# A change to a kernel

A Trainium2 kernel in Tile. Each change is traced through the code before it is run; then its result is given, and at the end why.

## The inputs

From the reference program:

~~~python
kernel_name = 'mk_macaron_d2_jaxref_r8_5292e3'
~~~

The reference program's inputs, by name, type and shape:

~~~text
L0_attn_x: float32 [2, 512, 512]
L0_attn_norm_w: float32 [512]
L0_attn_in_proj_w: float32 [18560, 512]
L0_attn_conv_w: float32 [10240, 4]
L0_attn_conv_b: float32 [10240]
L0_attn_dt_bias: float32 [128]
L0_attn_A_log: float32 [128]
L0_attn_Dp: float32 [128]
L0_attn_gnorm_w: float32 [8192]
L0_attn_out_proj_w: float32 [512, 8192]
L0_ffn_w1: int32 [5504, 64]
L0_ffn_s1: float32 [11008]
L0_ffn_w2: int32 [5504, 64]
L0_ffn_s2: float32 [11008]
L0_ffn_w3: int32 [5504, 64]
L0_ffn_s3: float32 [11008]
L1_attn_Wq: float32 [512, 512]
L1_attn_Wk: float32 [128, 512]
L1_attn_Wv: float32 [128, 512]
L1_attn_Wo: float32 [512, 512]
L1_ffn_Wq: float32 [64, 512]
L1_ffn_Wr: float32 [48, 64]
L1_ffn_aux_keys: float32 [128, 64]
L1_ffn_aux_values: float32 [128, 512]
L1_ffn_Wvd: float32 [32, 512]
L1_ffn_Wvu: float32 [512, 32]
L1_ffn_Wu1: float32 [128, 512]
L1_ffn_bu1: float32 [128]
L1_ffn_Wu2: float32 [1, 128]
L1_ffn_bu2: float32 [1]
L1_ffn_gate_w1: float32 []
L1_ffn_gate_bias: float32 []
L1_ffn_log_rel: float32 [128]
~~~

## The kernel

This version passes the check below. Parts that the changes do not touch are left out, as marked.

~~~python
from contextlib import ExitStack, contextmanager
import numpy as np
import concourse.bacc as bacc
import concourse.bass as bass
import concourse.tile as tile
from concourse import mybir
from concourse.bass_utils import run_bass_kernel_spmd as run_spmd
F32 = mybir.dt.float32
BF16 = mybir.dt.bfloat16
F32R = mybir.dt.float32r
I32 = mybir.dt.int32
AF = mybir.ActivationFunctionType
ALU = mybir.AluOpType
AX = mybir.AxisListType
P = 128
NB, S, D = 2, 512, 512
NT = NB * S // P
NC = S // P
KD = D // P
# ... lines 20 to 24 left out
    tiles = [(k[4 * i : 4 * i + 4], [(n, 0, P)]) for n, k in enumerate(kinds) for i in range(2)]
# ... lines 26 to 33 left out
NH, HP, NG = 128, 64, 8
PAIRS = NH // NG // 2
NPT = NH // 2
OT_HID, OT_B, OT_C, OT_DT = NPT, 2 * NPT, 2 * NPT + NG, 2 * NPT + 2 * NG
AH, AKV, HD = 32, 8, 16
BOT, RDIM, NSLOT, VB = 64, 48, 128, 32
BIG = 1e30
class Step:
    def __init__(self, g, b, q):
        self.g, self.b, self.q = g, b, q
        self.ct = g * PAIRS + q
        self.h0 = 2 * self.ct
        self.n = f"{self.ct}_{b}"
    def after(self):
        g, b = divmod(NB * self.g + self.b + 1, NB)
        return (g, b) if g < NG else None
class Memory:
    def __init__(self, k, n, pool, work):
        self.k, self.nc, self.n, self.pool, self.work = k, k.nc, n, pool, work
        self.hT, self.start, self.turn = k.norm_parts(f"m{n}", self.half, lazy=True)
        self.steps = k.norm_steps
        self.mv, self.rstd = k.norm_values
# ... lines 56 to 62 stand in the diff
    def half(self, t, h):
        x = self.k.x[t]
        self.nc.vector.scalar_tensor_tensor(
            out=x, in0=h, scalar=0.5, in1=x, op0=ALU.mult, op1=ALU.add
        )
        return h
    def spread(self):
        nc, n, lv = self.nc, self.n, self.u
# ... lines 71 to 76 stand in the diff
        nc.tensor.matmul(pt, lhsT=self.k.ones, rhs=tot, start=True, stop=True)
        nc.vector.tensor_scalar(
            out=tot, in0=pt, scalar1=1.0 / (NB * S), scalar2=1e-6, op0=ALU.mult, op1=ALU.add
        )
        nc.vector.reciprocal(tot, tot)
        nc.vector.tensor_scalar(
            out=lv, in0=lv, scalar1=tot, scalar2=0.5, op0=ALU.mult, op1=ALU.mult
        )
    def learn(self, b):
        nc, n, m = self.nc, self.n, self.m
        pz = self.k.ps("dd", [P, S], f"pmz{n}_{b}")
        for k in range(KD):
            nc.tensor.matmul(
                pz, lhsT=m["m_wu1"][:, k, :], rhs=self.hT[b][:, k, :],
                start=k == 0, stop=k == KD - 1,
            )
        z, th = self.work("acc", f"mz{n}_{b}"), self.work("th", f"mt{n}_{b}")
        nc.scalar.activation(z, pz, AF.Identity, bias=m["m_cols"][:, 0:1])
        self.th[b] = z, th
    def gelu(self, b):
        nc, (z, th) = self.nc, self.th[b]
        nc.vector.tensor_tensor(out=th, in0=z, in1=z, op=ALU.mult)
        nc.vector.tensor_scalar(
            out=th, in0=th, scalar1=0.044715, scalar2=1.0, op0=ALU.mult, op1=ALU.add
        )
        nc.vector.tensor_tensor(out=th, in0=th, in1=z, op=ALU.mult)
        nc.scalar.activation(th, th, AF.Tanh, scale=float(np.sqrt(2.0 / np.pi)))
    def learned(self, b):
        nc, n, m = self.nc, self.n, self.m
        z, th = self.th.pop(b)
# ... lines 107 to 113 stand in the diff
                start=True, stop=True,
# ... lines 115 to 123 stand in the diff
                start=k == 0, stop=k == KD - 1,
            )
        q = self.q[b] = self.work("q", f"mq{n}_{b}")[:BOT]
# ... lines 127 to 133 stand in the diff
    def score(self, b, c):
        nc, n, m = self.nc, self.n, self.m
        t = b * NC + c
        cs = slice(c * P, (c + 1) * P)
        ps = self.k.ps("y", [P, 2, NSLOT], f"psc{n}_{t}")
        nc.tensor.matmul(ps[:, 0, :], lhsT=self.rq[b][:, cs], rhs=m["rk"], start=True, stop=True)
        nc.tensor.matmul(ps[:, 1, :], lhsT=self.q[b][:, cs], rhs=m["m_keys"], start=True, stop=True)
        sc, at, rest = (
            self.pool.tile([P, NSLOT], F32, tag=x, name=f"{x}{n}_{t}", bufs=1 + (x == "at"))
            for x in ("sc", "at", "rest")
        )
        for i, (dst, size) in enumerate(((sc, RDIM), (at, BOT))):
            nc.vector.scalar_tensor_tensor(
                out=dst, in0=ps[:, i, :], scalar=1.0 / float(np.sqrt(size)), in1=m["rel"],
                op0=ALU.mult, op1=ALU.add,
            )
        top = self.pool.tile([P, 8], F32, tag="top", name=f"top{n}_{t}", bufs=2)
        nc.vector.max(out=top, in_=sc)
        nc.vector.match_replace(out=rest, in_to_replace=top, in_values=sc, imm_value=-3e38)
        nc.vector.tensor_tensor(out=rest, in0=rest, in1=sc, op=ALU.is_equal)
        nc.vector.scalar_tensor_tensor(
            out=at, in0=rest, scalar=-BIG, in1=at, op0=ALU.mult, op1=ALU.add
        )
        nc.vector.tensor_reduce(out=top[:, 0:1], in_=at, axis=AX.X, op=ALU.max, negate=True)
        nc.scalar.activation(
            at, at, AF.Exp, bias=top[:, 0:1], accum_out=self.sums[:, t : t + 1]
        )
        self.at[t] = at
    def weight(self, b, c):
# ... lines 163 to 208 stand in the diff
        nc = self.nc
        self.const = ctx.enter_context(tc.tile_pool(name="const", bufs=1))
        self.xpool = ctx.enter_context(tc.tile_pool(name="xpool", bufs=1))
        self.dram = ctx.enter_context(
            tc.tile_pool(name="scratch", bufs=1, space=bass.MemoryType.DRAM)
        )
        masks = self.const.tile([P, 4, P], F32, name="masks")
        nc.sync.dma_start(out=masks, in_=a["masks"])
        self.ident = masks[:, 0, :]
        self.upper = masks[:, 1, :]
        self.below = masks[:, 2, :]
        self.ones = masks[:, 3, :]
        self.eps = self.const.tile([P, 2], F32, name="eps")
        nc.vector.memset(self.eps[:, 0:1], EPS)
        nc.vector.memset(self.eps[:, 1:2], 4.0 * EPS)
        self.npool = ctx.enter_context(tc.tile_pool(name="npool", bufs=1))
        self.x = [
            self.xpool.tile([P, D], F32, name=f"x{t}", tag=f"x{t}") for t in range(NT)
        ]
        self.normed = None
        self.load(0)
# ... lines 230 to 233 left out
    def ssm_const(self):
# ... lines 235 to 237 left out
        ):
            self.sc = pool
            self.small = pool.tile([P, 80 * 5 + 2 * NPT + KD], F32, name="small")
            self.later = pool.tile([P, S], F32, name="later")
            self.bias = pool.tile([P, 2, NH], F32, name="bias")
# ... lines 243 to 260 left out
    def ps(self, tag, shape, name):
        if tag not in self.psum:
            tag = "s"
        return self.psum[tag].tile(shape, F32, tag=tag, name=name)
# ... lines 265 to 268 left out
    def w2(self, src, name):
        t = self.w2pool.tile([P, D], F32, tag="w2", name=name)
        self.nc.sync.dma_start(out=t, in_=src)
        return t
    def norm_parts(self, tag, each=None, gain=None, lazy=False):
        nc, pool = self.nc, self.npool
        mv = pool.tile([P, NT, 2], F32, tag="mv", name=f"mv_{tag}", bufs=2)
        rstd = pool.tile([P, NT], F32, tag="rstd", name=f"rstd_{tag}", bufs=2)
# ... lines 277 to 284 left out
        def root(t, to):
            nc.scalar.activation(
                rstd[:, t:to], mv[:, t:to, 1], AF.Sqrt, bias=self.eps[:, 0:1]
            )
        def centre(t):
            r = rstd[:, t : t + 1]
            h = pool.tile([P, D], F32, tag="h", name=f"h_{tag}{t}", bufs=3)
            nc.vector.tensor_scalar(
                out=h, in0=self.x[t], scalar1=mv[:, t, 0:1], scalar2=r,
                op0=ALU.subtract, op1=ALU.mult,
            )
            done[t] = h if each is None else each(t, h)
        def start(t):
# ... lines 298 to 300 left out
            nc.vector.reciprocal(r, r)
            centre(t)
        def over(t, to):
            nc.vector.reciprocal(rstd[:, t:to], rstd[:, t:to])
        self.norm_steps = stats, root, over, centre
        def turn(t, bank="tr"):
            h = done.pop(t)
            pt = self.ps(bank, [P, KD, P], f"hps_{tag}{t}")
            for k in range(KD):
                nc.tensor.transpose(pt[:, k, :], h[:, k * P : (k + 1) * P], self.ident)
            c = t % NC
            if hT[t // NC] is None:
                hT[t // NC] = new(t // NC)
            dst = hT[t // NC][:, :, c * P : (c + 1) * P]
            if gain is None:
                nc.scalar.copy(dst, pt)
            else:
                nc.vector.tensor_tensor(
                    out=dst, in0=pt, in1=gain.unsqueeze(2).to_broadcast([P, KD, P]), op=ALU.mult
# ... lines 320 to 335 left out
    def unpack_in(self, pool, which, ht):
# ... lines 337 to 340 left out
        sc = pool.tile([P, KD, P], F32, tag="sc", name=f"sc{which}_{ht}", bufs=3)
        for half in range(2):
            rows = slice(half * 64, half * 64 + 64)
            nc.sync.dma_start(out=wi[rows], in_=q)
            nc.sync.dma_start(out=sc[rows], in_=s[half].partition_broadcast(64))
# ... lines 346 to 349 left out
        nc.vector.tensor_tensor(out=wt, in0=wi, in1=sc, op=ALU.mult)
        return wt
    def unpack_out(self, pool, ht):
        nc = self.nc
        wi = pool.tile([P, D], I32, tag="wi", name=f"wi2_{ht}", bufs=3)
        sc = pool.tile([P, D], F32, tag="sc", name=f"sc2_{ht}", bufs=3)
        nc.sync.dma_start(out=wi, in_=self.a["q2"][ht])
        for qd in range(4):
            rows = slice(qd * 32, qd * 32 + 32)
            nc.sync.dma_start(
                out=sc[rows], in_=self.a["s2"][ht, qd].partition_broadcast(32)
# ... lines 361 to 367 left out
        wt = self.w2pool.tile([P, D], F32, tag="w2", name=f"w2_{ht}")
        nc.vector.tensor_tensor(out=wt, in0=wi, in1=sc, op=ALU.mult)
        return wt
    def ffn_norm(self, n):
        hT, _, turn = self.norm_parts(f"f{n}")
        return hT, self.norm_steps, turn
    def ffn(self, n, then=None, during=None):
# ... lines 375 to 379 left out
        def weight(which, ht):
            if first:
                t = (
                    self.unpack_out(pool, ht)
                    if which == 2
                    else self.unpack_in(pool, which, ht)
                )
                keep = self.dram.tile(
                    list(t.shape), F32, name=f"keep{which}_{ht}", tag=f"k{which}_{ht}"
                )
                keeps.append((keep, t))
                self.kept[which, ht] = keep
                return t
            load = self.w2 if which == 2 else self.w
            return load(self.kept[which, ht], f"wk{which}_{ht}")
# ... lines 395 to 400 left out
        def product(dst, w, x, start=True, stop=True):
            for k in range(2):
                nc.tensor.matmul(
                    dst, lhsT=w[:, k, :], rhs=x[:, k, :],
                    start=start and k == 0, stop=stop and k == 1, skip_group_check=True,
                )
        def sums(ht):
            w1, w3 = weight(1, ht), weight(3, ht)
            lo, hi = slice(0, 2), slice(2, 4)
            if ht:
# ... lines 411 to 414 left out
                tt(s[:, lo], w3[:, lo], w3[:, hi], ALU.add)
                tt(s[:, hi], s[:, lo], w1[:, lo], ALU.subtract)
                tt(u[:, hi], w1[:, lo], w3[:, lo], ALU.subtract)
                tt(u[:, lo], w1[:, hi], s[:, hi], ALU.subtract)
# ... lines 419 to 429 left out
        def gated(g, a):
            th = self.early.tile([P, S], F32, tag="th", name="th", bufs=2)
            nc.scalar.activation(th, a, AF.Tanh, scale=0.5)
            nc.vector.scalar_tensor_tensor(
                out=g, in0=th, scalar=1.0, in1=a, op0=ALU.add, op1=ALU.mult
            )
        def begin(ht):
            w1, w3, s, u = ws[ht]
            g = act[ht]
            x, r2, r7 = st[ht] = tuple(
                self.ps(tag, [P, S], f"f{tag}{n}_{ht}") for tag in ("mm", "dd", "y")
            )
            product(x, w1[:, :2], hT[0][:, :2], stop=False)
            nc.scalar.copy(g[:, 0, :], x)
            product(r2, w1[:, 2:], hT[0][:, 2:])
        def begun(ht):
            g = act[ht]
            tt(g[:, 0, :], st[ht][1], g[:, 0, :], ALU.add)
        def middle(ht):
# ... lines 449 to 451 left out
            product(x, s[:, 2:], T[1], start=False, stop=False)
            nc.scalar.copy(u2, x)
            product(r7, v[:, 2:], T[2], stop=False)
            product(x, s[:, :2], T[0], start=False, stop=False)
            nc.scalar.copy(u4, x)
            gated(act[ht][:, 0, :], act[ht][:, 0, :])
            tt(u4, r7, u4, ALU.add)
            st[ht] = x, r7, u2, u4
        def end(ht):
            w1, w3, s, u = ws.pop(ht)
            x, r7, u2, u4 = st.pop(ht)
            g = act[ht]
            product(x, u[:, :2], hT[1][:, 2:], start=False)
            product(r7, w3[:, 2:], T[3], start=False)
            gated(g[:, 1, :], x)
            tt(g[:, 1, :], g[:, 1, :], u4, ALU.mult)
            tt(u2, r7, u2, ALU.add)
            tt(g[:, 0, :], g[:, 0, :], u2, ALU.mult)
        with tc.tile_pool(name=f"ffn{n}", bufs=2) as pool, self.in_order():
# ... lines 471 to 478 left out
            U = [
                self.early.tile([P, 2, S], F32, tag=x, name=f"U{n}_{x}") for x in ("end", "whole")
# ... lines 481 to 496 left out
            sums(0)
            if first:
                self.load(1)
            p0 = banks(0, "mm" if first else "y", "dd" if first else "y")
            plain(0, 0, 0, *p0)
            if not first:
                plain(0, 0, 1, *p0)
                sums(1)
            for t in range(NC, NT):
# ... lines 506 to 511 left out
            over(NT - 1, NT)
            centre(NT - 1)
            if not first:
                begin(1)
            for t in range(NC + 1, NT):
# ... lines 517 to 521 left out
            p1 = banks(1, "mm", "dd")
            for i in range(2):
                plain(0, 1, i, *p1)
            tt(T[0], hT[1][:, :2], hT[0][:, :2], ALU.subtract)
            tt(T[1], hT[1][:, 2:], T[0], ALU.subtract)
            if first:
                sums(1)
            tt(T[2], hT[1][:, 2:], hT[1][:, :2], ALU.subtract)
            tt(T[3], hT[0][:, 2:], T[1], ALU.subtract)
# ... lines 531 to 533 left out
            w2.append(weight(2, 0))
            for ht in range(1, NHT):
# ... lines 536 to 538 left out
                if ht > 1:
                    end(ht - 1)
                keep()
                if ht + 1 < NHT:
                    sums(ht + 1)
                middle(ht)
                w2.append(weight(2, ht))
            keep()
            end(NHT - 1)
            parts = then() if then is not None else None
            if parts is not None:
                hT, start, turn = parts
            for t in range(NT):
                b, c = divmod(t, NC)
                po = self.ps("mm", [P, D], f"fo{n}_{t}")
                for ht in range(NHT):
                    nc.tensor.matmul(
                        po, lhsT=act[ht][:, b, c * P : (c + 1) * P], rhs=w2[ht],
                        start=ht == 0, stop=ht == NHT - 1,
                    )
                    if parts is not None:
                        during(t, ht, hT)
                if parts is not None and t > 0:
                    turn(t - 1)
                nc.vector.scalar_tensor_tensor(
                    out=self.x[t], in0=po, scalar=0.25, in1=self.x[t],
                    op0=ALU.mult, op1=ALU.add,
                )
                if parts is not None and t < NT - 1:
# ... lines 568 to 572 left out
    def ssm(self, hT, start, turn):
        tc, nc = self.tc, self.nc
        self.hT, self.start, self.turn = hT, start, turn
        with ExitStack() as ctx:
            self.sp = ctx.enter_context(tc.tile_pool(name="ssm", bufs=1))
            ctx.enter_context(self.banks("psum_s", tr=1, po=4, dd=1, mm=1, y=1))
# ... lines 579 to 585 left out
    def ssm_norm(self):
# ... lines 587 to 589 left out
        nc.sync.dma_start(out=self.bias, in_=a["ssm_rows"].partition_broadcast(P))
# ... lines 591 to 596 left out
        ms = self.sc.tile([P, NT], F32, name="ms")
        def each(t, h):
            nc.gpsimd.tensor_tensor(out=self.x[t], in0=self.x[t], in1=h, op=ALU.add)
            sq = self.sc.tile([P, D], F32, tag="sqn", name=f"sqn{t}", bufs=2)
            m = ms[:, t : t + 1]
            nc.scalar.activation(sq, h, AF.Square, accum_out=m)
            nc.scalar.activation(m, m, AF.Sqrt, bias=self.eps[:, 0:1], scale=1.0 / D)
            nc.vector.reciprocal(m, m)
# ... lines 605 to 607 left out
    def dt_z(self, b):
        nc, (z, e, o) = self.nc, self.zeo
        bs = slice(b * NC, (b + 1) * NC)
# ... lines 611 to 617 left out
        nc.vector.tensor_tensor(
            out=z[:, bs, :], in0=pz, in1=self.bias[:, 0:1, :].to_broadcast([P, NC, NH]), op=ALU.add
        )
    def dt_exp(self, b):
        nc, (z, e, o) = self.nc, self.zeo
        bs = slice(b * NC, (b + 1) * NC)
        nc.scalar.activation(e[:, bs, :], z[:, bs, :], AF.Abs)
        nc.scalar.activation(e[:, bs, :], e[:, bs, :], AF.Exp, scale=-1.0)
    def dt_one(self, b):
        nc, (z, e, o) = self.nc, self.zeo
        bs = slice(b * NC, (b + 1) * NC)
        nc.vector.tensor_scalar(
            out=o[:, bs, :], in0=e[:, bs, :], scalar1=1.0, scalar2=None, op0=ALU.add
        )
    def dt_log(self, b):
        nc = self.nc
        bs = slice(b * NC, (b + 1) * NC)
        z, e, o = (v[:, bs, :] for v in self.zeo)
        nc.scalar.activation(self.dt[:, bs, :], o, AF.Ln)
        nc.vector.scalar_tensor_tensor(
            out=e, in0=o, scalar=-1.0, in1=e, op0=ALU.add, op1=ALU.subtract
        )
        nc.scalar.activation(o, self.dt[:, bs, :], AF.Exp, scale=-1.0)
    def dt_rest(self, b):
        nc = self.nc
        bs = slice(b * NC, (b + 1) * NC)
        z, e, o = (v[:, bs, :] for v in self.zeo)
        dt = self.dt[:, bs, :]
        nc.vector.tensor_tensor(out=e, in0=e, in1=o, op=ALU.mult)
        nc.vector.tensor_tensor(out=dt, in0=dt, in1=e, op=ALU.subtract)
    def a_dt(self, b):
        nc = self.nc
        bs = slice(b * NC, (b + 1) * NC)
        z, e, o = (v[:, bs, :] for v in self.zeo)
        dt = self.dt[:, bs, :]
        nc.vector.scalar_tensor_tensor(
            out=dt, in0=z, scalar=0.0, in1=dt, op0=ALU.max, op1=ALU.add
        )
        nc.vector.scalar_tensor_tensor(
            out=e, in0=dt, scalar=-1.0, in1=self.bias[:, 1:2, :].to_broadcast([P, NC, NH]),
            op0=ALU.mult, op1=ALU.mult,
        )
    def decay(self, b, name, tag):
        nc = self.nc
        bs = slice(b * NC, (b + 1) * NC)
        m = {"start": self.upper, "dt_end": self.below, "whole": self.ones}[name]
        pd = self.ps(tag, [P, NC, NH], f"pd_{name}{b}")
        nc.tensor.matmul(pd, lhsT=m, rhs=self.zeo[1][:, bs, :], start=True, stop=True)
        d = self.dec[name][:, bs, :]
        nc.scalar.activation(d, pd, AF.Exp)
        if name == "dt_end":
            nc.vector.tensor_tensor(out=d, in0=d, in1=self.dt[:, bs, :], op=ALU.mult)
    def row(self, b, i, tag):
# ... lines 671 to 673 left out
        pt = self.ps(tag, [P, NC, P], f"rt{i}_{b}")
        for c in range(NC):
            nc.tensor.transpose(pt[:, c, :], v[:, b * NC + c, :], self.ident)
        if b and i:
            to = self.early.tile([P, S], F32, tag="th", name=f"row{i}_{b}", bufs=2)
        else:
            to = to[:, b * NC : (b + 1) * NC, :].rearrange("p c t -> p (c t)")
        nc.vector.tensor_copy(to, pt.rearrange("p c t -> p (c t)"))
        nc.sync.dma_start(out=self.rows[b][:, i, :], in_=to)
    def ssm_setup(self, t, ht, hT):
        nc = self.nc
        if (t, ht) == (NC + 1, 1):
# ... lines 686 to 691 left out
            z, e, o, self.dt, end, whole = (
                self.early.tile([P, NT, NH], F32, tag=x, name=x)
                for x in ("z", "e", "o", "dt", "end", "whole")
            )
            self.zeo = [z, e, o]
            self.dec = {"start": z, "dt_end": end, "whole": whole}
            self.wdt = self.w(self.a["w_in"][OT_DT], "wdt")
            nc.scalar.activation(self.bias[:, 1, :], self.bias[:, 1, :], AF.Exp)
# ... lines 700 to 702 left out
            self.group_b(0, 0, late, "dd")
            self.group_c(0, 0, late, "dd")
            for first, taps, end in late:
                first()
                taps()
                end()
# ... lines 709 to 712 left out
        elif (t, ht) == (NC + 3, 2):
            self.decay(0, "start", "y")
            self.row(0, 0, "tr")
        elif (t, ht) == (NC + 3, 4):
            self.decay(0, "whole", "y")
            self.decay(0, "dt_end", "dd")
        elif (t, ht) == (NC + 3, 6):
            self.row(0, 1, "tr")
    def setup_later(self, n, part):
        for at, f, *args in (
# ... lines 723 to 727 left out
            ((5, 2), self.decay, "start", "tr"),
            ((5, 3), self.row, 0, "tr"),
            ((6, 2), self.row, 1, "tr"),
            ((6, 3), self.decay, "dt_end", "tr"),
            ((7, 2), self.decay, "whole", "tr"),
        ):
            if at == (n, part):
                f(1, *args)
    def project(self, wt, b, name, tag="mm"):
# ... lines 737 to 742 left out
    def first_tap(self, p, ct, name):
        w = self.convw[:, ct, :]
        acc = self.early.tile([P, S], F32, tag="acc", name=f"acc_{name}", bufs=2)
        self.nc.scalar.activation(acc, p, AF.Identity, bias=w[:, 4:5], scale=w[:, 3:4])
        return p, w, acc, name
    def conv_taps(self, p, w, acc, name):
        for s in range(1, 4):
            self.nc.vector.scalar_tensor_tensor(
                out=acc[:, s:], in0=p[:, : S - s], scalar=w[:, 3 - s : 4 - s],
                in1=acc[:, s:], op0=ALU.mult, op1=ALU.add,
            )
        th = self.early.tile([P, S], F32, tag="th", name=f"th_{name}", bufs=2)
        self.nc.scalar.activation(th, acc, AF.Tanh)
        return th
    def silu(self, out, th, acc):
        self.nc.vector.scalar_tensor_tensor(
            out=out, in0=th, scalar=1.0, in1=acc, op0=ALU.add, op1=ALU.mult
# ... lines 760 to 764 left out
    def group_conv(self, g, b, late, tag, name, ot, ct, bufs):
# ... lines 766 to 771 left out
        def taps():
            sh["th" + name] = self.conv_taps(*c)
        def end():
            sh[name] = self.early.tile([P, S], F32, tag=name, name=n, bufs=bufs)
            self.silu(sh[name], sh["th" + name], c[2])
        late.append((first, taps, end))
    def group_b(self, g, b, late, tag="mm"):
        self.group_conv(g, b, late, tag, "BT", OT_B, NPT, 1)
    def group_c(self, g, b, late, tag="mm"):
        self.group_conv(g, b, late, tag, "CT", OT_C, NPT + NG, 2)
    def group_bt(self, g, b):
        nc, sh = self.nc, self.sh[g, b]
        pt = self.ps("tr", [P, NC, P], f"bt{g}_{b}")
        for c in range(NC - 1):
            nc.tensor.transpose(pt[:, c, :], sh["BT"][:, c * P : (c + 1) * P], self.ident)
        sh["Btok"] = self.sp.tile([P, NC - 1, P], F32, tag="Btok", name=f"Btok{g}_{b}", bufs=2)
        nc.scalar.copy(sh["Btok"], pt[:, : NC - 1, :])
    def group_cb(self, g, b, tag="tr"):
# ... lines 790 to 801 left out
    def within(self, cur):
# ... lines 803 to 807 left out
        for i in range(2):
            m = self.sp.tile([P, S], F32, tag="M", name=f"M{cur.n}_{i}", bufs=4)
            self.nc.vector.tensor_tensor_scan(
                out=m, data0=rows[:, i, 0, :], data1=self.later, initial=0.0,
                op0=ALU.add, op1=ALU.mult,
# ... lines 813 to 826 left out
    def gather(self, p2):
        if p2.q == 0:
            self.po = [self.ps("po", [P, D], f"po{p2.n}_{c}") for c in range(NC)]
        for c in range(NC):
            self.nc.tensor.matmul(
                self.po[c], lhsT=p2.yg[:, c * P : (c + 1) * P], rhs=self.wo[p2.ct],
                start=p2.q == 0, stop=p2.q == PAIRS - 1,
            )
    def period(self, n):
        nc, sp, a = self.nc, self.sp, self.a
        at = lambda i: self.steps[i] if 0 <= i < len(self.steps) else None
        cur, p1, p2 = at(n), at(n - 1), at(n - 2)
        late = []
        if p1 is not None:
# ... lines 841 to 843 left out
            nc.scalar.activation(v, p1.pg, AF.Tanh, scale=0.5)
            hc = sp.tile([P, NC, P], F32, tag="hc", name=f"hc{p1.n}", bufs=1)
            dt = self.dt[:, b * NC : b * NC + NC, h0 : h0 + 2]
            nc.vector.tensor_tensor(
                out=hc.rearrange(split, h=2), in0=p1.pt.rearrange(split, h=2),
# ... lines 849 to 851 left out
            for c in range(NC - 1):
                for i in range(2):
                    ch = slice(i * HP, (i + 1) * HP)
                    nc.scalar.mul(
                        hd[:, c, ch], p1.pt[:, c, ch],
# ... lines 857 to 859 left out
        if cur is not None:
# ... lines 861 to 864 left out
            p = self.project(self.gw[OT_HID + cur.ct], b, f"cp_h{cur.n}", "dd")
            after = cur.after()
            if after is not None and q == PAIRS - 3:
                self.group_b(*after, late)
            if after is not None and q == PAIRS - 2:
# ... lines 870 to 876 left out
            if n == 0:
                cur.pg = self.project(self.gw[cur.ct], b, f"pg{cur.n}")
                self.start(NT - 1)
            if n != 1:
                conv = self.first_tap(p, cur.ct, f"h{cur.n}")
            if n == 0 or late:
                th = self.conv_taps(*conv)
            if n == 0:
                self.group_bt(0, 0)
                self.turn(NT - 1, "po")
                self.group_cb(0, 0, "po")
# ... lines 888 to 893 left out
        if p1 is not None:
            pst = self.ps("tr", [P, NC, P], f"st{p1.n}")
# ... lines 896 to 902 left out
            for c in range(1, NC - 1):
                for i in range(2):
                    ch = slice(i * HP, (i + 1) * HP)
                    h = p1.h0 + i
                    nc.vector.scalar_tensor_tensor(
                        out=st[:, c, ch], in0=st[:, c - 1, ch],
                        scalar=self.dec["whole"][:, p1.b * NC + c, h : h + 1],
                        in1=pst[:, c, ch], op0=ALU.mult, op1=ALU.add,
# ... lines 911 to 913 left out
        for one in late:
            one[0]()
        if n == len(self.steps):
            centre(1)
        if p2 is not None:
            if n != len(self.steps):
                self.gather(p2)
            if p2.q == PAIRS - 1:
                pr = self.ps("tr", [P, NC], f"pr{p2.n}")
                for c in range(NC):
                    nc.tensor.matmul(
                        pr[:, c : c + 1], lhsT=p2.ssum[:, c * P : (c + 1) * P],
# ... lines 926 to 928 left out
                nc.scalar.activation(
                    r, pr, AF.Sqrt, bias=self.eps[:, 1:2], scale=1.0 / (PAIRS * P)
                )
                nc.vector.reciprocal(r, r)
        if cur is not None and after is not None:
# ... lines 934 to 937 left out
        if cur is not None:
            if n > 0:
                nc.scalar.activation(cur.M[1], cur.M[1], AF.Exp)
                self.setup_later(n, 1)
                if not late:
                    th = self.conv_taps(*conv)
            for one in late:
                one[1]()
# ... lines 946 to 948 left out
            self.silu(cur.hid, th, conv[2])
        if n == len(self.steps) + 1:
            for c in range(NC):
                x = self.x[p2.b * NC + c]
                nc.vector.scalar_tensor_tensor(
                    out=x, in0=self.po[c], scalar=r[:, c : c + 1], in1=x,
                    op0=ALU.mult, op1=ALU.add,
                )
        elif p2 is not None and p2.q == PAIRS - 1:
            for half in range(2):
                add = self.early.tile([P, 2, D], F32, tag="ez"[half], name=f"add{p2.n}_{half}", bufs=1)
                for i in range(2):
                    c = 2 * half + i
                    nc.scalar.mul(add[:, i, :], self.po[c], r[:, c : c + 1])
                    x = self.x[p2.b * NC + c]
                    nc.gpsimd.tensor_tensor(out=x, in0=x, in1=add[:, i, :], op=ALU.add)
        self.setup_later(n, 2)
        if p1 is not None:
# ... lines 967 to 987 left out
            nc.vector.scalar_tensor_tensor(
                out=p1.yg, in0=p1.hid, scalar=self.skip[:, p1.ct : p1.ct + 1], in1=py,
                op0=ALU.mult, op1=ALU.add,
# ... lines 991 to 995 left out
            else:
                sq = sp.tile([P, S], F32, tag="sq", name=f"sq{p1.n}", bufs=1)
                nc.scalar.activation(sq, p1.yg, AF.Square)
                nc.gpsimd.tensor_tensor(out=self.ssum, in0=self.ssum, in1=sq, op=ALU.add)
# ... lines 1000 to 1004 left out
        for one in late:
            one[2]()
        if n == len(self.steps):
            centre(2)
            turn(0)
            turn(1, "mm")
            centre(3)
        elif n == len(self.steps) + 1:
            self.normed[2](2, "dd")
            self.normed[2](3, "mm")
# ... lines 1015 to 1018 left out
        if cur is not None:
            if n:
                cur.pg = self.project(self.gw[cur.ct], b, f"pg{cur.n}")
            cur.pt = self.ps("tr", [P, NC, P], f"ht{cur.n}")
            for c in range(NC):
                nc.tensor.transpose(
                    cur.pt[:, c, :], cur.hid[:, c * P : (c + 1) * P], self.ident
# ... lines 1026 to 1028 left out
    def memory_setup(self, pool):
        with self.tc.tile_pool(name="mem_made", bufs=1) as made:
            self.memory_constants(pool, made)
    def memory_constants(self, pool, made):
        nc, a = self.nc, self.a
        m = self.m = {}
        for name, shape in (
            ("m_wq", [P, KD, BOT]), ("m_wr", [BOT, RDIM]), ("m_keys", [BOT, NSLOT]),
            ("m_vals", [P, KD, NSLOT]), ("m_wvd", [P, KD, VB]), ("m_wvu", [VB, D]),
            ("m_wu1", [P, KD, P]), ("m_cols", [P, 2]),
        ):
            at = made if name in ("m_vals", "m_wvd", "m_wvu") else pool
            m[name] = at.tile(shape, F32, name=name)
# ... lines 1042 to 1044 left out
        sc = m["sc"] = pool.tile([P, 3], F32, name="m_sc")
        nc.sync.dma_start(out=sc, in_=a["m_sc"].partition_broadcast(P))
        nc.vector.tensor_scalar(out=sc, in0=sc, scalar1=0.5, scalar2=None, op0=ALU.mult)
        p = self.ps("tr", [P, S], "p_rk")
        nc.tensor.matmul(
            p[:RDIM, :NSLOT], lhsT=m["m_wr"], rhs=m["m_keys"], start=True, stop=True
        )
        m["rk"] = pool.tile([RDIM, NSLOT], F32, name="m_rk")
        nc.scalar.copy(m["rk"], p[:RDIM, :NSLOT])
        p = self.ps("tr", [P, S], "p_vd")
        for k in range(KD):
            nc.tensor.matmul(
                p[:VB, :NSLOT], lhsT=m["m_wvd"][:, k, :], rhs=m["m_vals"][:, k, :],
                start=k == 0, stop=k == KD - 1,
            )
        vd = made.tile([VB, NSLOT], F32, name="m_vd")
        nc.scalar.copy(vd, p[:VB, :NSLOT])
        p = self.ps("tr", [P, D], "p_vu")
        nc.tensor.matmul(p, lhsT=vd, rhs=m["m_wvu"], start=True, stop=True)
        m["slots"] = pool.tile([P, D], F32, name="m_slots")
        nc.scalar.copy(m["slots"], p)
    def memory(self, then):
        with self.tc.tile_pool(name="mem0", bufs=1) as pool:
            m = Memory(
                self, 0, pool, lambda tag, name: pool.tile([P, S], F32, tag=tag, name=name, bufs=2)
            )
            for t in range(NT):
# ... lines 1072 to 1077 stand in the diff
                m.query(b)
                m.route(b)
                m.learned(b)
                for c in range(NC):
                    m.score(b, c)
                    m.weight(b, c)
                m.gate(b)
            with self.in_order():
                hT, _, turn = then()
                stats, root, over, centre = self.norm_steps
                for t in range(NT):
                    m.add(t)
                    stats(t)
                    if t % NC == NC - 1:
                        root(t + 1 - NC, t + 1)
                    if t == NC:
                        over(0, NC)
                        for one in range(NC):
                            if one == NC - 1:
                                turn(0)
                            centre(one)
                        for one in range(1, NC):
                            turn(one)
                over(NC, NT)
                for t in range(NC, NT - 1):
                    centre(t)
                return hT, turn, centre
    def begin_last(self, pool):
        pairs = {}
        def work(tag, name):
            if tag == "wT":
                return pool.tile([P, S], F32, name=name)
            if self.tail is not None:
                return self.tail.tile([P, S], F32, name=name)
            if tag in ("acc", "q"):
                pair = self.ap.tile([P, 2, S], F32, tag="r2", name=name, bufs=2)
                pairs["th" if tag == "acc" else "rq"] = pair[:, 1, :]
                return pair[:, 0, :]
            return pairs.pop(tag)
        self.last, self.tail = Memory(self, 1, pool, work), None
    def end_last(self):
        m = self.last
        stats, root, over, centre = m.steps
        with self.in_order():
# ... lines 1122 to 1146 stand in the diff
        self.ws = {t: self.w(a["a_wqk"][t], f"a_wqk{t}") for t in (4, 0, 1, 2, 3)}
        self.rope = pool.tile([P, 4, S], F32, name="rope")
        nc.sync.dma_start(out=self.rope, in_=a["rope"])
        self.future = pool.tile([P, S], F32, name="future")
        nc.sync.dma_start(out=self.future, in_=a["a_future"])
        self.spread = pool.tile([P, 7, P], F32R, name="spread")
        self.pick = pool.tile([P, 8, P], F32R, name="pick")
        nc.gpsimd.dma_start(out=self.spread, in_=a["a_spread"])
        nc.gpsimd.dma_start(out=self.pick, in_=a["a_pick"])
        self.awo = [self.w2(a["a_wo"][k], f"a_wo{k}") for k in range(KD)]
        self.mask = pool.tile([P, 2, P], BF16, name="mask")
        nc.gpsimd.tensor_copy(self.mask[:, 0, :], self.ident)
        nc.gpsimd.tensor_scalar(
            out=self.mask[:, 1, :], in0=self.below, scalar1=-BIG, scalar2=None, op0=ALU.mult
        )
        self.V = [pool.tile([P, NC, AKV, 32], F32, name=f"V{b}") for b in range(NB)]
        for v in self.V:
            nc.gpsimd.memset(v, 0.0)
            nc.gpsimd.memset(v[:, :, :, HD : HD + 1], 1.0)
        self.tops = [pool.tile([P, 4, 32], F32, name=f"top{i}") for i in range(NC)]
        for top in self.tops:
            nc.gpsimd.memset(top, 0.0)
# ... lines 1169 to 1180 left out
    def attend(self, turn, centre):
# ... lines 1182 to 1185 left out
        def measure(n=1):
            for one in ahead[:n]:
                self.maxima(0, 0, *one)
            del ahead[:n]
        for n in range(len(first) + 2):
            if n > 1:
                self.rotated(*first[n - 2])
            p = self.ps("pq", [P, S], f"pqk_{n}") if n < len(first) else None
            rot = self.ps("pq", [P, S], f"prot_{n}") if 0 < n <= len(first) else None
# ... lines 1195 to 1201 left out
            if n == 0:
                centre(NT - 1)
# ... lines 1204 to 1228 left out
        def at(n, f, *args):
            job(*divmod(n, NC), f, *args)
        for c in range(NC):
            at(37 + 2 * c, self.out_turn, 0, c, 0, KD)
            at(38 + 2 * c, self.out_product, 0, c, 0, KD, "s")
            at(38 + 2 * c, stats, c)
            at(46 + c, centre, c)
            at(47 + c, m.turn, c)
            at(56 + 2 * c - (c == 3), m.score, 0, c)
            at(57 + 2 * c - (c == 3), m.weight, 0, c)
        at(45, root, 0, NC)
        jobs[divmod(46, NC)].insert(0, (over, (0, NC)))
        for n, f in ((51, m.learn), (52, m.query), (53, m.gelu), (54, m.route), (55, m.learned)):
            at(n, f, 0)
# ... lines 1243 to 1246 left out
        tiles = [(b, t) for b in range(NB) for t in range(8)]
# ... lines 1248 to 1254 left out
        for n, (b, t, j) in enumerate(steps):
            to = tiles[n // NC + 1] if n // NC + 1 < len(tiles) else None
            for one in order[j]:
                if one == "weights":
                    self.weights_of(b, t, j)
                elif one == "weigh":
                    if n:
                        self.weigh(*steps[n - 1])
                elif one == "normalise":
                    if n:
                        self.normalise(*tiles[n // NC - 1])
                elif to:
                    self.maxima(*to, *one)
# ... lines 1268 to 1274 left out
        pt = self.ps("s", [P, NC, P], "pot_last")
        oT = self.ap.tile([P, NC, P], F32, tag="oT", name="oT_last", bufs=3)
        for c in range(NC):
            o = self.O[1][:, c].rearrange("p t d -> p (t d)")
            self.nc.tensor.transpose(pt[:, c, :], o[:, k * P :], self.ident)
        self.nc.scalar.copy(oT, pt)
        for c in range(NC):
            self.out_product(1, c, k, KD, "mx", {k: oT[:, c, :]})
    def parts(self, hi, lo, x):
        self.nc.scalar.copy(hi, x)
        self.nc.vector.tensor_tensor(out=lo, in0=x, in1=hi, op=ALU.subtract)
    def qk(self, b, u, half, p=None):
        nc, pool = self.nc, self.ap
        if half == 0:
            self.st[b, u] = {"p": self.ps("s", [P, S], f"pqk{u}_{b}") if p is None else p}
# ... lines 1290 to 1308 left out
    def rotate(self, b, u, p=None):
        nc = self.nc
        st = self.st[b, u]
        p = self.ps("s", [P, S], f"prot{u}_{b}") if p is None else p
        for i, x in enumerate(st["parts"]):
            nc.tensor.matmul(p, lhsT=self.spread[:, 0, :], rhs=x, start=i == 0, stop=i == 1)
# ... lines 1315 to 1317 left out
        nc.gpsimd.tensor_tensor(out=r[:, 0, :], in0=r[:, 0, :], in1=r[:, 1, :], op=ALU.add)
    def rotated(self, b, u):
# ... lines 1320 to 1327 left out
        nc.gpsimd.tensor_tensor(out=lo, in0=r[:, 0, :], in1=hi, op=ALU.subtract)
        st["rparts"] = hi, lo
    def spread_out(self, b, u, n, tag):
# ... lines 1331 to 1333 left out
        if u < 4:
            for i, x in enumerate(parts):
                nc.tensor.matmul(
                    pd, lhsT=self.spread[:, 1 + 2 * n + i, :], rhs=x, start=i == 0, stop=i == 1
# ... lines 1338 to 1341 left out
        nc.tensor.matmul(pd, lhsT=self.spread[:, 5 + half, :], rhs=parts[i], start=True, stop=True)
# ... lines 1343 to 1353 left out
    def maxima(self, b, t, first, *tiles):
        nc = self.nc
        ps = [self.ps("mx", [P, S], f"s{b}_{t}_{tiles[0]}_{first + y}") for y in range(2)]
        at, o = {}, 0
        for i in tiles:
            at[i] = slice(o, o + (i + 1) * P)
            o += (i + 1) * P
        for i in tiles:
            for y in range(2):
                rows = slice(32 * (first + y), 32 * (first + y) + 32)
                nc.tensor.matmul(
                    ps[y][:, at[i]], lhsT=self.q2[t][rows, b, i * P : (i + 1) * P],
# ... lines 1366 to 1368 left out
        for y in range(2):
            s = first + y
            for i in tiles:
                nk = (i + 1) * P
                junk = self.ap.tile([P, S], F32, tag="junk", name=f"j{b}_{t}_{i}_{s}", bufs=2)
                nc.vector.tensor_tensor_reduce(
                    out=junk[:, :nk], in0=ps[y][:, at[i]], in1=self.future[:, S - nk :],
                    scale=1.0, scalar=-3e38, op0=ALU.add, op1=ALU.max,
                    accum_out=self.tops[i][:, s, t : t + 1],
                )
    def turn_maxima(self, b, t):
        nc = self.nc
        pt = self.ps("s", [P, NC, P], f"pm{b}_{t}")
        for i, top in enumerate(self.tops):
            nc.tensor.transpose(pt[:, i, :], top.rearrange("p s r -> p (s r)"), self.ident)
        mT = self.mT[b, t] = self.ap.tile([P, S], F32R, tag="mT", name=f"mT{b}_{t}", bufs=2)
        nc.vector.tensor_scalar(
            out=mT, in0=pt.rearrange("p c t -> p (c t)"), scalar1=-1.0, scalar2=None, op0=ALU.mult
        )
    def weights_of(self, b, t, j):
# ... lines 1389 to 1391 left out
        ps = [self.ps("pq", [P, 2, S], f"w{b}_{t}_{j}_{x}") for x in range(2)]
# ... lines 1393 to 1413 left out
    def weigh(self, b, t, j):
# ... lines 1415 to 1417 left out
        w = self.wt.pop((b, t, j))
# ... lines 1419 to 1428 left out
    def normalise(self, b, t):
        nc = self.nc
        pt = self.ps("s", [P, NC, 4, 32], f"po{b}_{t}")
        for c in range(NC):
            nc.tensor.transpose(
                pt[:, c, :, :].rearrange("p s d -> p (s d)"), self.oraw[:, c * P : (c + 1) * P],
# ... lines 1435 to 1439 left out
        nc.vector.reciprocal(r, pt[:, :, :, HD])
        nc.vector.tensor_tensor(
            out=self.O[b][:, :, t, :].rearrange("p c (s d) -> p c s d", d=HD),
            in0=pt[:, :, :, :HD],
            in1=r.unsqueeze(3).to_broadcast([P, NC, 4, HD]), op=ALU.mult,
        )
    def out_turn(self, b, c, k0, k1):
        nc = self.nc
        o = self.O[b][:, c].rearrange("p t d -> p (t d)")
        pt = self.ps("s", [P, KD, P], f"pot{b}_{c}_{k0}")
        for k in range(k0, k1):
            nc.tensor.transpose(pt[:, k, :], o[:, k * P : (k + 1) * P], self.ident)
# ... lines 1452 to 1454 left out
        nc.scalar.copy(oT[:, k0:k1, :], pt[:, k0:k1, :])
    def out_product(self, b, c, k0, k1, tag, oT=None):
        nc = self.nc
        oT = oT or {k: self.oT[b, c][:, k, :] for k in range(k0, k1)}
        po = self.ps(tag, [P, D], f"pao{b}_{c}_{k0}")
        for k in range(k0, k1):
            nc.tensor.matmul(po, lhsT=oT[k], rhs=self.awo[k], start=k == k0, stop=k == k1 - 1)
        xt = self.x[b * NC + c]
        nc.vector.tensor_tensor(out=xt, in0=po, in1=xt, op=ALU.add)
    def store(self):
        for t in range(NT):
            self.nc.sync.dma_start(out=self.out[t * P : (t + 1) * P, :], in_=self.x[t])
def body(tc, a, out):
    with ExitStack() as ctx:
        k = Kernel(tc, ctx, a, out)
        four = {"tr": 2, "mm": 2, "dd": 2, "y": 2}
# ... lines 1471 to 1476 left out
        with k.banks("psum_e", dd=2, y=2, tr=2, mm=2):
# ... lines 1478 to 1481 left out
        with tc.tile_pool(name="mem1", bufs=1) as pool:
            k.begin_last(pool)
            with k.banks("psum_b", pq=2, mx=2, av=1, s=1):
# ... lines 1485 to 1530 left out
def layout(v):
    a = {"x": v["L0_attn_x"].reshape(NB * S, D), "masks": masks()}
# ... lines 1533 to 1540 left out
    w = by_hidden(np.concatenate([w, w], axis=1).reshape(D, HID).T)
    a["q2"] = w.reshape(NHT, P, D)
    s = np.repeat(v["L0_ffn_s2"], 2).reshape(D, HID // 32).T
    s = by_hidden(s, 32)
    a["s2"] = s.reshape(NHT, 4, D)
    a["w_in"] = w_tiles(v["L0_attn_in_proj_w"])
    a["w_out"] = v["L0_attn_out_proj_w"].T.reshape(NPT, P, D)
# ... lines 1548 to 1572 left out
    q = v["L1_attn_Wq"].reshape(AH, HD, D)[order].reshape(AH * HD, D)
# ... lines 1574 to 1579 left out
    a["a_wo"] = v["L1_attn_Wo"].T.reshape(AH, HD, D)[order].reshape(KD, P, D)
# ... lines 1581 to 1583 left out
def kernel(**inputs):
# ... lines 1585 to 1593 left out
    out = nc.dram_tensor("out_0_dram", (NB * S, D), F32, kind="ExternalOutput").ap()
# ... lines 1595 to 1597 left out
    return r.results[0]["out_0_dram"].reshape(NB, S, D)
~~~

## The check

Each version is built for the chip and then run in the instruction-level simulator with its race detector on. The run must end, and the outputs must be finite and agree with the reference within bounds. A version can fail by a data race, a semaphore race, a deadlock, NaN or inf, wrong values, a read of memory that it has not written, or a refusal by the build. The simulator fills memory that was never written with NaN and refuses most reads of bytes that still belong to an earlier tile. Tile gives a tile its slot at its first write; tiles of one tag take their slots in the order in which the code first writes them, while other ready work may be reordered; a deadlock over slots is found when the kernel is built.

## Change 1, to the kernel above

~~~diff
--- before.py
+++ after.py
@@ -56,7 +56,7 @@
         self.sums = pool.tile([P, NT], F32, name=f"wsum{n}")
         self.u = pool.tile([P, NT], F32, name=f"u{n}")
         self.g = pool.tile([P, NT], F32, name=f"gate{n}")
-        self.th, self.q, self.rq, self.at, self.wT = {}, {}, {}, {}, {}
+        self.th, self.q, self.rq, self.at, self.wT, self.po = {}, {}, {}, {}, {}, {}
     @property
     def m(self):
         return self.k.m
@@ -71,6 +71,8 @@
         nc.vector.tensor_tensor(out=lv, in0=self.mv[:, :, 1], in1=self.rstd, op=ALU.mult)
         nc.vector.tensor_tensor(out=lv, in0=lv, in1=self.rstd, op=ALU.mult)
         nc.scalar.activation(lv, lv, AF.Ln, bias=self.k.ones[:, 0:1])
+    def mean(self):
+        nc, n, lv = self.nc, self.n, self.u
         tot = self.pool.tile([P, 1], F32, name=f"tot{n}")
         nc.vector.tensor_reduce(out=tot, in_=lv, axis=AX.X, op=ALU.add)
         pt = self.k.ps("y", [P, 1], f"ptot{n}")
@@ -107,7 +109,7 @@
         nc.vector.scalar_tensor_tensor(
             out=th, in0=th, scalar=1.0, in1=z, op0=ALU.add, op1=ALU.mult
         )
-        pl = self.k.ps("y", [P, NC], f"pl{n}_{b}")
+        pl = self.k.ps("dd", [P, NC], f"pl{n}_{b}")
         for c in range(NC):
             nc.tensor.matmul(
                 pl[:, c : c + 1], lhsT=th[:, c * P : (c + 1) * P], rhs=m["m_cols"][:, 1:2],
@@ -115,9 +117,9 @@
             )
         g = self.g[:, b * NC : (b + 1) * NC]
         nc.scalar.activation(g, pl, AF.Tanh, bias=m["sc"][:, 0:1], scale=0.25)
-    def query(self, b):
+    def query(self, b, tag="mm"):
         nc, n, m = self.nc, self.n, self.m
-        pq = self.k.ps("dd", [P, S], f"pmq{n}_{b}")
+        pq = self.k.ps(tag, [P, S], f"pmq{n}_{b}")
         for k in range(KD):
             nc.tensor.matmul(
                 pq[:BOT], lhsT=m["m_wq"][:, k, :], rhs=self.hT[b][:, k, :],
@@ -127,7 +129,7 @@
         nc.scalar.copy(q, pq[:BOT])
     def route(self, b):
         nc, n, m, q = self.nc, self.n, self.m, self.q[b]
-        pr = self.k.ps("dd", [P, S], f"pmr{n}_{b}")
+        pr = self.k.ps("tr", [P, S], f"pmr{n}_{b}")
         nc.tensor.matmul(pr[:RDIM], lhsT=m["m_wr"], rhs=q, start=True, stop=True)
         rq = self.rq[b] = self.work("rq", f"mrq{n}_{b}")[:RDIM]
         nc.scalar.copy(rq, pr[:RDIM])
@@ -163,46 +165,52 @@
         nc, n = self.nc, self.n
         if c == 0:
             self.wT[b] = self.work("wT", f"mw{n}_{b}")
-        pw = self.k.ps("dd", [P, P], f"pmw{n}_{b}_{c}")
+        pw = self.k.ps("tr", [P, P], f"pmw{n}_{b}_{c}")
         nc.tensor.transpose(pw, self.at.pop(b * NC + c), self.k.ident)
         nc.scalar.copy(self.wT[b][:, c * P : (c + 1) * P], pw)
-    def gate(self, b):
+    def gate(self, b, end=None):
         nc, m = self.nc, self.m
         bs = slice(b * NC, (b + 1) * NC)
         g, sums = self.g[:, bs], self.sums[:, bs]
-        nc.vector.tensor_scalar(
-            out=g, in0=g, scalar1=1.0, scalar2=1.25, op0=ALU.add, op1=ALU.mult
-        )
-        nc.vector.tensor_tensor(out=g, in0=g, in1=self.u[:, bs], op=ALU.add)
-        for one, two, op0, op1 in (
-            (0.0, 5.0, ALU.max, ALU.min),
-            (0.5, 1.0 / 1.5, ALU.subtract, ALU.mult),
-            (0.0, 1.0, ALU.max, ALU.min),
-        ):
-            nc.vector.tensor_scalar(out=g, in0=g, scalar1=one, scalar2=two, op0=op0, op1=op1)
-        nc.scalar.activation(g, g, AF.Tanh, bias=m["sc"][:, 2:3], scale=m["sc"][:, 1:2])
-        nc.vector.reciprocal(sums, sums)
-        nc.vector.tensor_scalar(
-            out=g, in0=g, scalar1=1.0, scalar2=0.5, op0=ALU.add, op1=ALU.mult
-        )
-        nc.vector.scalar_tensor_tensor(
-            out=g, in0=g, scalar=0.05, in1=g, op0=ALU.is_ge, op1=ALU.mult
-        )
-        nc.vector.scalar_tensor_tensor(
-            out=g, in0=g, scalar=0.5, in1=sums, op0=ALU.mult, op1=ALU.mult
-        )
-    def add(self, t):
-        nc = self.nc
+        if end is not True:
+            nc.vector.tensor_scalar(
+                out=g, in0=g, scalar1=1.0, scalar2=1.25, op0=ALU.add, op1=ALU.mult
+            )
+            nc.vector.tensor_tensor(out=g, in0=g, in1=self.u[:, bs], op=ALU.add)
+            for one, two, op0, op1 in (
+                (0.0, 5.0, ALU.max, ALU.min),
+                (0.5, 1.0 / 1.5, ALU.subtract, ALU.mult),
+                (0.0, 1.0, ALU.max, ALU.min),
+            ):
+                nc.vector.tensor_scalar(out=g, in0=g, scalar1=one, scalar2=two, op0=op0, op1=op1)
+            nc.scalar.activation(g, g, AF.Tanh, bias=m["sc"][:, 2:3], scale=m["sc"][:, 1:2])
+            nc.vector.tensor_scalar(
+                out=g, in0=g, scalar1=1.0, scalar2=0.5, op0=ALU.add, op1=ALU.mult
+            )
+            nc.vector.scalar_tensor_tensor(
+                out=g, in0=g, scalar=0.05, in1=g, op0=ALU.is_ge, op1=ALU.mult
+            )
+        if end is not False:
+            nc.vector.reciprocal(sums, sums)
+            nc.vector.scalar_tensor_tensor(
+                out=g, in0=g, scalar=0.5, in1=sums, op0=ALU.mult, op1=ALU.mult
+            )
+    def product(self, t, tag="mm"):
         b, c = divmod(t, NC)
-        po = self.k.ps("mm", [P, D], f"pmo{self.n}_{t}")
-        nc.tensor.matmul(
+        po = self.po[t] = self.k.ps(tag, [P, D], f"pmo{self.n}_{t}")
+        self.nc.tensor.matmul(
             po, lhsT=self.wT[b][:, c * P : (c + 1) * P], rhs=self.m["slots"],
             start=True, stop=True,
         )
+    def to_x(self, t):
         x = self.k.x[t]
-        nc.vector.scalar_tensor_tensor(
-            out=x, in0=po, scalar=self.g[:, t : t + 1], in1=x, op0=ALU.mult, op1=ALU.add
-        )
+        self.nc.vector.scalar_tensor_tensor(
+            out=x, in0=self.po.pop(t), scalar=self.g[:, t : t + 1], in1=x,
+            op0=ALU.mult, op1=ALU.add,
+        )
+    def add(self, t):
+        self.product(t)
+        self.to_x(t)
 class Kernel:
     def __init__(self, tc, ctx, a, out):
         self.tc, self.nc, self.a, self.out = tc, tc.nc, a, out
@@ -1072,6 +1080,7 @@
                 m.start(t)
                 m.turn(t)
             m.spread()
+            m.mean()
             for b in range(NB):
                 m.learn(b)
                 m.gelu(b)
@@ -1122,25 +1131,40 @@
             for t in range(NC, NT):
                 stats(t)
             root(NC, NT)
+            for t in range(NC):
+                m.product(t, "y" if t < 2 else "mm")
             over(NC, NT)
             for t in range(NC, NT):
                 centre(t)
                 m.turn(t)
-        m.spread()
-        m.query(1)
-        m.route(1)
-        m.learn(1)
-        for c in range(NC):
-            m.score(1, c)
-            m.weight(1, c)
-        m.gelu(1)
-        m.learned(1)
-        m.gate(0)
-        for t in range(NC):
-            m.add(t)
-        m.gate(1)
-        for t in range(NC, NT):
-            m.add(t)
+                if t == NC + 1:
+                    m.spread()
+            m.mean()
+            m.query(1, "dd")
+            m.gate(0)
+            for t in range(NC):
+                m.to_x(t)
+            m.route(1)
+            m.score(1, 0)
+            m.score(1, 1)
+            m.learn(1)
+            m.weight(1, 0)
+            m.score(1, 2)
+            m.weight(1, 1)
+            m.gelu(1)
+            m.score(1, 3)
+            m.weight(1, 2)
+            m.learned(1)
+            m.product(NC)
+            m.gate(1, False)
+            m.product(NC + 1)
+            m.weight(1, 3)
+            m.gate(1, True)
+            for t in range(NC, NT):
+                if t > NC + 1:
+                    m.product(t, "y")
+            for t in range(NC, NT):
+                m.to_x(t)
     def attention_setup(self, pool):
         nc, a = self.nc, self.a
         self.wv = self.w(a["a_wv"], "a_wv")
~~~

### Trace

1. The diff, hunk by hunk.
- `Memory.__init__`: a new dict `self.po`.
- `spread`/`mean`: `spread` now ends after the `AF.Ln`. The total, the ones-matmul into PSUM tag "y" and the scaling of `self.u` move to `mean`.
- `learned`: `pl` moves from tag "y" to "dd".
- `query`: tag "dd" becomes a parameter with default "mm". `route`: "dd" becomes "tr".
- `weight`: `pw` moves from "dd" to "tr".
- `gate`: split by `end` (None, False, True), with the reciprocal of `sums` moved to the second part.
- `add`: split into `product(t, tag)`, which fills `self.po[t]`, and `to_x(t)`, which pops it.
- `memory`: a call `m.mean()` after `m.spread()`.
- `end_last`: four products are issued early, on tags "y","y","mm","mm". The remaining work for b=1 is reordered and placed inside `in_order()`.

2. New names. `self.po` on `Memory` is set in `__init__`. `product` writes `self.po[t]` before any `to_x(t)` pops it: t=0..3 before the first `to_x` loop, 4 and 5 by `m.product(NC)` and `m.product(NC + 1)`, and 6 and 7 by the loop `if t > NC + 1`. `mean` binds `nc, n, lv` itself and uses `self.pool`, which `__init__` sets. No name is missing.

3. `mem0`. `spread` then `mean` is the old sequence with nothing between. `learn`, `query`, `route`, `learned`, `score` and `weight` each take one PSUM tile and drain it by a copy, an activation or a vector instruction that needs nothing from a later tile. `add(t)` does `product(t)` then `to_x(t)`, so one "mm" tile is filled and read in turn. No cycle arises there.

4. `attend`. Under `psum_b` the tags are `pq=2, mx=2, av=1, s=1`. `ps` maps any tag not in that set to "s". So "mm", "tr" and "dd" fall to "s", as the old "dd" and "y" did. The jobs `query`, `route`, `learned` and `weight` still open and drain one tile each, so the renaming alone alters nothing there.

5. The split of `gate`. With `end=None` both parts run. The old order put the reciprocal of `sums` between the Tanh and the affine; it touches only `sums`, so moving it later leaves the numbers the same. In `end_last`, `gate(1, False)` writes `g` after `learned(1)` has filled it, and `gate(1, True)` multiplies by `sums` after `score(1, 3)` has issued its `accum_out`. The values hold.

6. Order of reads for b=1. `product(NC)` is t=4, c=0, and reads columns 0:128 of `wT[1]`, written by `weight(1, 0)` earlier. `product(NC + 1)` reads columns 128:256, written by `weight(1, 1)` earlier. t=6 and 7 follow `weight(1, 2)` and `weight(1, 3)`. Tag "at" has two buffers: scores 0 and 1 fill them, weight 0 frees one before score 2, weight 1 frees one before score 3. That closes without a stall.

7. `spread` at `t == NC + 1`. It reads `self.rstd` and `self.mv` over all eight tiles. `root(NC, NT)` and `over(NC, NT)` have already been issued for tiles 4..7, and tiles 0..3 were handled in the `attend` jobs `root` at 45 and `over` at 46. Both inputs are written, and `lv` is `self.u`, as before.

8. The early products. First trip t=0: `m.product(t, "y" if t < 2 else "mm")` fills a "y" tile `pmo1_0`. t=1 fills a second "y" tile. t=2 and t=3 fill two "mm" tiles. Their only readers are `to_x(0)` to `to_x(3)`, through `self.po.pop(t)`. So all four tiles stay live until that loop. `wT[0]` and `slots` are ready, so these matmuls themselves can run.

9. What else takes "y" or "mm" before that loop? `m.turn(t)` uses its default "tr" bank. `spread` has no PSUM tile now. `m.mean()` has `pt = self.k.ps("y", [P, 1], f"ptot{n}")`: a third "y" tile while two are live. `query(1, "dd")` uses "dd". So the question is whether "y" has a third slot, and if not, whether one of the two can be freed before `pt` is needed.

10. Can a slot be freed first? The first free comes after `to_x(0)`, which reads `self.g[:, 0:1]`. That column is finished by `gate(0)`, which contains `in1=self.u[:, bs]`. `self.u` gets its final value in the last `tensor_scalar` of `mean`, with `scalar1=tot`. `tot` comes from `pt`, written by the ones-matmul. The chain is: `pt` needs a "y" slot, the slot needs `to_x(0)` or `to_x(1)`, that needs `gate(0)`, that needs `mean`, and that needs `pt`.
The cycle lies in data and slots, so no reordering undoes it: tiles of one tag are first written in code order, which puts `pt` after both products.

11. How many "y" slots are there? The body lines that open the banks around `end_last` are left out. The printed `four = {"tr": 2, "mm": 2, "dd": 2, "y": 2}` and `psum_e` both give two, and the Trainium skill gives PSUM eight banks per partition, which four tags of two fill exactly. If the fallback tag "s" with one slot applied instead, `product(1)` would already block on `product(0)`. Only a bank layout with at least three "y" slots and two "mm" slots would escape. The new code itself is shaped for pairs: two products on "y", two on "mm", two scores in a row on "y", then products 6 and 7 on "y". A third "y" slot is not ruled out by a printed line, but nothing printed provides one.

12. The remaining places. After the loop of `to_x(0..3)`, `score(1, 0)` and `score(1, 1)` would take the two freed "y" slots and are drained by vector instructions. Products 4 and 5 would take "mm". `learn(1)` and `learned(1)` take "dd" and drain. No second cycle appears. `to_x` reads one PSUM operand and two SBUF ones on the Vector engine, which the old `add` also needed and which the single-PSUM-input rule of the Trainium skill's PSUM page allows.

13. Weighing. The values, names and reads hold up. The fault met first is in `end_last`: two live "y" tiles wait for `to_x`, which depends through `gate(0)` on `mean`, which asks for a third "y" slot. With two "y" slots this is certain on every schedule, and a slot deadlock is found when the kernel is built. The doubt left is the unseen bank count around `end_last`. The forecast is a deadlock.

Verdict before the run: it deadlocks (chance of passing: 8 in 100).

### Result

The version deadlocked.

~~~text
DeadlockException: Deadlock detected!
Tile ptot1_18439 (needed by I-18440, InstMatmult from kernel.py::79) is waiting for a slot of tag 'y' of pool 'psum_c_y' (bufs=2); all of that tag's slots are held by pmo1_0_18388, pmo1_1_18390.
If the tiles on a line above must be live at the same time, raise bufs= for their tag or give some of them another tag.
  line 1619, in kernel: with tile.TileContext(nc) as tc:
~~~

## Trying a fix

Steps 9 and 10 of the trace found it: `ptot1` is the third "y" tile, and `pmo1_0` and `pmo1_1` hold both slots of `psum_c_y` (bufs=2), which settles step 11's count. The total needs another tag; "dd" is unheld until `query(1, "dd")`.

~~~diff
--- before.py
+++ after.py
@@ -76,5 +76,5 @@
         tot = self.pool.tile([P, 1], F32, name=f"tot{n}")
         nc.vector.tensor_reduce(out=tot, in_=lv, axis=AX.X, op=ALU.add)
-        pt = self.k.ps("y", [P, 1], f"ptot{n}")
+        pt = self.k.ps("dd", [P, 1], f"ptot{n}")
         nc.tensor.matmul(pt, lhsT=self.k.ones, rhs=tot, start=True, stop=True)
         nc.vector.tensor_scalar(
~~~

On "dd", `ptot1` waits for no product; `mean`, `gate(0)` and `to_x` can follow and free both "y" and both "mm" tiles before later code asks for them. `pq`, `pmz` and `pl` share "dd" with it, but each is drained without needing a later tile. No bank is added. In `memory`, `psum_e` gives "dd" two slots. The remaining doubt is a fault hidden behind the deadlock or in left-out code. Chance of passing: 90 in 100.

The patched version passed the check.

The pass confirms that `ptot1` on "dd" removes the wait and that the check finds no second fault behind it; the patched version was not run on a chip. The try rests on left-out lines in two places: the lines that open `psum_c`, with its count of "dd" slots, are not printed, and neither is the call that would place `memory` under `psum_e`. The early products and the reordering stay as the change made them; in `end_last`, `ptot` now shares "dd" with `pq`, `pmz` and `pl`. No other place to mend shows in the printed lines.

## Why change 1 failed

The deciding rule, in the message: a tile waits while all slots of its tag are held. Here the cycle is closed by data as well as slots, so no schedule that keeps the first writes of tag "y" in code order escapes it. In the kernel before the change, `spread` with its "y" tile ran before every `add` in `end_last`, and `add` read its "mm" tile at once.

On a chip. The build stops while the instructions are being ordered, so no program exists and nothing reaches a chip.

The trace in hindsight. Steps 8 to 10 decided it. Step 11 left the bank count around `end_last` open because the lines that open the banks are left out; the message settles it for "y". Step 6 is loose, though right that no cycle forms, in "That closes without a stall": `score(1, 2)` reuses the buffer of `score(1, 0)`, so its write must wait for the transpose in `weight(1, 0)`; this wait ends. Step 12 named no second fault, and the patched version bears that out for the simulator.

To carry over. When a change writes tiles early and reads them later, count the slots of their tag and list every tile of that tag first written in between. Where the slots run out, check whether the late reader that would free one depends on a tile that waits for it, as `to_x` did on `ptot` through `mean` and `gate`.
